# A change to a kernel

A Trainium2 kernel in Tile. Each change is traced through the code before it is run; then its result is given, and at the end why.

## The inputs

The reference program's inputs, by name, type and shape:

~~~text
x: float32 [128, 128, 512]
adj: float32 [128, 128]
L0_gnn_Wq: float32 [512, 512]
L0_gnn_Wk: float32 [512, 512]
L0_gnn_Wv: float32 [512, 512]
L1_gnn_Wq: float32 [512, 512]
L1_gnn_bq: float32 [512]
L1_gnn_Wk: float32 [512, 512]
L1_gnn_bk: float32 [512]
L1_gnn_Wv: float32 [512, 512]
L1_gnn_bv: float32 [512]
~~~

## The kernel

This version passes the check below.

~~~python
from contextlib import ExitStack
import concourse.bass as bass
import concourse.tile as tile
from concourse import mybir
from concourse.bass import ts
from concourse.masks import make_identity
from concourse._compat import with_exitstack
F32 = mybir.dt.float32
AF = mybir.ActivationFunctionType
ALU = mybir.AluOpType
AX = mybir.AxisListType
P = 128
G = 4
EPS = 1e-5
NEG = -1.0e9
@with_exitstack
def kernel_body(
    ctx: ExitStack,
    tc: tile.TileContext,
    x: bass.AP,
    adj: bass.AP,
    wq0: bass.AP,
    wk0: bass.AP,
    wv0: bass.AP,
    wq1: bass.AP,
    bq1: bass.AP,
    wk1: bass.AP,
    bk1: bass.AP,
    wv1: bass.AP,
    bv1: bass.AP,
    out: bass.AP,
):
    nc = tc.nc
    B, N, D = x.shape
    assert N == P and B % G == 0
    KD = D // P
    H, HD = 8, 64
    NH = KD
    NG = B // G
    HF = D // 2
    PSUM = bass.MemoryType.PSUM
    const = ctx.enter_context(tc.tile_pool(name="const", bufs=1))
    xpool = ctx.enter_context(tc.tile_pool(name="xpool", bufs=10))
    hpool = ctx.enter_context(tc.tile_pool(name="hpool", bufs=1))
    ppool = ctx.enter_context(tc.tile_pool(name="ppool", bufs=1))
    rpool = ctx.enter_context(tc.tile_pool(name="rpool", bufs=4))
    npool = ctx.enter_context(tc.tile_pool(name="npool", bufs=3))
    tpool = ctx.enter_context(tc.tile_pool(name="tpool", bufs=2))
    wpool = ctx.enter_context(tc.tile_pool(name="wpool", bufs=3))
    work = ctx.enter_context(tc.tile_pool(name="work", bufs=2))
    small = ctx.enter_context(tc.tile_pool(name="small", bufs=8))
    scratch = ctx.enter_context(
        tc.tile_pool(name="scratch", bufs=4, space=bass.MemoryType.DRAM)
    )
    ps_mm = ctx.enter_context(tc.tile_pool(name="ps_mm", bufs=4, space=PSUM))
    ps_s = ctx.enter_context(tc.tile_pool(name="ps_s", bufs=1, space=PSUM))
    ps_o = ctx.enter_context(tc.tile_pool(name="ps_o", bufs=2, space=PSUM))
    x_tiles = {}
    def load(g: int):
        for b in range(G):
            xb = xpool.tile([P, D], F32, tag="xb", name=f"xb_{g}_{b}")
            nc.sync.dma_start(xb, x[g * G + b])
            x_tiles[g, b] = xb
    load(0)
    ident = const.tile([P, P], F32, tag="ident", name="ident")
    make_identity(nc, ident)
    ones = const.tile([P, 1], F32, tag="ones", name="ones")
    nc.vector.memset(ones, 1.0)
    mhalf = const.tile([P, G], F32, tag="mhalf", name="mhalf")
    nc.vector.memset(mhalf, -0.5)
    W11, W21, W22, T1, T2, T3, T4N = range(7)
    wc = {
        n: const.tile([P, 7, 2, HF], F32, tag=f"wc_{n}", name=f"wc_{n}") for n in ("a", "v0", "q", "k", "v1")
    }
    def sums(n: str, w12, eng):
        c = wc[n]
        eng.tensor_tensor(c[:, T1], w12, c[:, W11], ALU.subtract)
        eng.tensor_tensor(c[:, T2], c[:, W22], c[:, T1], ALU.subtract)
        eng.tensor_tensor(c[:, T3], c[:, W22], w12, ALU.subtract)
        eng.tensor_tensor(c[:, T4N], c[:, W21], c[:, T2], ALU.subtract)
    raw = {}
    for name, w, tag in (("q", wq0, "pq"), ("k", wk0, "pk"), ("v", wv0, "pv0")):
        t = ppool.tile([P, KD, D], F32, tag=tag, name=f"raw_{name}")
        nc.scalar.dma_start(t, w.rearrange("(k p) d -> p k d", p=P))
        raw[name] = t
    adj_sb = const.tile([P, P], F32, tag="adj", name="adj_sb")
    nc.scalar.dma_start(adj_sb, adj)
    w12 = {}
    for name, w in (("q", wq1), ("k", wk1), ("v1", wv1)):
        wr = w.rearrange("(k p) d -> p k d", p=P)
        nc.scalar.dma_start(wc[name][:, W11 : W21 + 1].rearrange("p h k d -> p (h k) d"), wr[:, :, 0:HF])
        nc.scalar.dma_start(wc[name][:, W22], wr[:, 2:4, HF:D])
        w12[name] = rpool.tile([P, 2, HF], F32, tag="r", name=f"w12_{name}")
        nc.scalar.dma_start(w12[name], wr[:, 0:2, HF:D])
    bq_sb = const.tile([P, NH], F32, tag="bq", name="bq_sb")
    nc.gpsimd.dma_start(bq_sb, bq1.rearrange("(e p) -> p e", p=P))
    bk_sb = const.tile([P, NH], F32, tag="bk", name="bk_sb")
    nc.gpsimd.dma_start(bk_sb, bk1.rearrange("(e p) -> p e", p=P))
    bv_sb = const.tile([P, H * HD], F32, tag="bv", name="bv_sb")
    nc.gpsimd.dma_start(bv_sb, bv1.partition_broadcast(P))
    mask = const.tile([P, P], F32, tag="mask", name="mask")
    nc.vector.tensor_scalar(mask, adj_sb, 0.0, NEG, ALU.is_equal, ALU.mult)
    def place(n: str, m: int, ps, w12, copy):
        copy(wc[n][:, W11 if m < 2 else W21, m % 2, :], ps[:, 0:HF])
        copy(w12[:, m, :] if m < 2 else wc[n][:, W22, m % 2, :], ps[:, HF:D])
    a12 = npool.tile([P, 2, HF], F32, tag="e", name="a12")
    for m in range(KD):
        pa = ps_mm.tile([P, D], F32, tag="mm", name=f"pa_{m}")
        for k in range(KD):
            nc.tensor.matmul(
                pa, lhsT=raw["q"][:, k, ts(m, P)], rhs=raw["k"][:, k, :],
                start=(k == 0), stop=(k == KD - 1),
            )
        place("a", m, pa, a12, nc.vector.tensor_copy)
    sums("a", a12, nc.vector)
    v12 = npool.tile([P, 2, HF], F32, tag="e", name="v12")
    for m in range(KD):
        pt = ps_mm.tile([P, KD, P], F32, tag="mm", name=f"pwv_{m}")
        for k in range(KD):
            nc.tensor.transpose(pt[:, k, :], raw["v"][:, k, ts(m, P)], ident)
        place("v0", m, pt.rearrange("p k e -> p (k e)"), v12, nc.scalar.copy)
    sums("v0", v12, nc.gpsimd)
    SC = HD**-0.5
    nc.gpsimd.tensor_scalar(wc["q"][:, 0:3], wc["q"][:, 0:3], SC, None, ALU.mult)
    nc.gpsimd.tensor_scalar(w12["q"], w12["q"], SC, None, ALU.mult)
    nc.gpsimd.tensor_scalar(bq_sb, bq_sb, SC, None, ALU.mult)
    for n in ("q", "k", "v1"):
        sums(n, w12[n], nc.gpsimd)
    EN = mybir.EngineType
    TB, BK = 4, 32
    def move_blocks(src, n: int, name: str):
        f = 8 * BK // n
        d = scratch.tile([n, P, TB, f], F32, tag=f"d{n}", name=f"d_{name}")
        nc.sync.dma_start(d.rearrange("n p j f -> p n (j f)"), src.rearrange("p n j f -> p n (j f)"))
        u = tpool.tile([P, n * TB, f], F32, tag="u", name=f"u_{name}")
        dv = d.rearrange("n (i q) j f -> j q (n i) f", q=BK)
        for j in range(TB):
            nc.sync.dma_start(u[j * BK : (j + 1) * BK], dv[j])
        return u
    class Product:
        def __init__(self, layer, n: str, dest, turned: bool, bias=None, name: str = ""):
            self.h, self.c, self.dest, self.turned = layer, wc[n], dest, turned
            self.bias, self.name, self.ps, self.r = bias, name, {}, {}
        def quarter(self, i, j):
            if self.turned:
                return self.dest[:, 2 * j : 2 * j + 2, i * HF : (i + 1) * HF]
            return self.dest[:, 2 * i : 2 * i + 2, j * HF : (j + 1) * HF]
        def mm(self, bank: str, w: int, xs, first: bool):
            if first:
                self.ps[bank] = ps_mm.tile([P, 2, HF], F32, tag="mm", name=f"{self.name}_{bank}")
            ps = self.ps[bank]
            for m in range(2):
                for k in range(2):
                    ws, xk = self.c[:, w, k, :], xs[:, k, :]
                    lhsT, rhs = (ws[:, ts(m, P)], xk) if self.turned else (xk[:, ts(m, P)], ws)
                    nc.tensor.matmul(
                        ps[:, m, :], lhsT=lhsT, rhs=rhs,
                        start=first and m == 0 and k == 0, stop=k == 1, skip_group_check=True,
                    )
            return ps
        def copy(self, to, ps, j):
            if self.bias is None:
                nc.scalar.copy(to, ps)
            elif self.turned:
                for m in range(2):
                    nc.scalar.activation(
                        to[:, m, :], ps[:, m, :], AF.Identity,
                        bias=self.bias[:, 2 * j + m : 2 * j + m + 1],
                    )
            else:
                row = self.bias[:, j * HF : (j + 1) * HF]
                nc.vector.tensor_tensor(to, ps, row[:, None, :].to_broadcast([P, 2, HF]), ALU.add)
        def keep(self, key: str, ps, j):
            self.r[key] = rpool.tile([P, 2, HF], F32, tag="r", name=f"{self.name}_{key}")
            self.copy(self.r[key], ps, j)
        def add(self, i, j, ps, key: str):
            nc.vector.tensor_tensor(self.quarter(i, j), ps, self.r.pop(key), ALU.add)
        def P1(self):
            self.keep("r1", self.mm("x", W11, self.h.x11, True), 0)
        def P2(self):
            self.add(0, 0, self.mm("y", W21, self.h.x12, True), "r1")
        def P5(self):
            self.keep("r5", self.mm("z", T1, self.h.s[0], True), 1)
        def P6(self):
            self.keep("r2", self.mm("x", T2, self.h.s[1], False), 1)
        def P3(self):
            self.add(0, 1, self.mm("z", W22, self.h.s[3], False), "r2")
        def P7(self):
            self.add(1, 1, self.mm("x", T3, self.h.s[2], False), "r5")
        def P4(self):
            self.copy(self.quarter(1, 0), self.mm("x", T4N, self.h.x22, False), 0)
    class Layer:
        n: int
        def __init__(self, g: int):
            n, self.g = self.n, g
            self.mv = small.tile([P, G, 2], F32, tag=f"mv{n}", bufs=2, name=f"mv{n}_{g}")
            self.rstd = small.tile([P, G], F32, tag=f"rstd{n}", bufs=2, name=f"rstd{n}_{g}")
            self.shift = small.tile([P, G], F32, tag=f"shift{n}", bufs=2, name=f"shift{n}_{g}")
            self.half = {}
        def norm(self, b):
            n, g = self.n, self.g
            st = small.tile([P, 6], F32, tag=f"st{n}", name=f"st{n}_{g}_{b}")
            nc.vector.bn_stats(st, x_tiles[g, b])
            nc.vector.bn_aggr(self.mv[:, b, :], st)
            if b % 2:
                two = slice(b - 1, b + 1)
                mean, rstd, shift = self.mv[:, two, 0], self.rstd[:, two], self.shift[:, two]
                nc.gpsimd.tensor_scalar(rstd, self.mv[:, two, 1], EPS, None, ALU.add)
                nc.gpsimd.tensor_tensor(rstd, rstd, mhalf[:, 0:2], ALU.pow)
                nc.vector.scalar_tensor_tensor(shift, mean, -1.0, rstd, ALU.mult, ALU.mult)
        def turn(self, i):
            n, g = self.n, self.g
            hn = npool.tile([P, 2, TB, KD, BK], F32, tag="e", name=f"hn{n}_{g}_{i}")
            for r in range(2):
                b = 2 * i + r
                nc.scalar.activation(
                    hn[:, r], x_tiles[g, b].rearrange("p (k j q) -> p j k q", j=TB, q=BK), AF.Relu,
                    bias=self.shift[:, b : b + 1], scale=self.rstd[:, b : b + 1],
                )
            u = move_blocks(hn.rearrange("p n j k q -> p n j (k q)"), 2, f"h{n}_{g}_{i}")
            half = hpool.tile([P, KD, HF], F32, tag=f"h{n}{i}", name=f"h{n}_{g}_{i}")
            nc.vector.transpose(
                half.rearrange("p k (t i) -> p t k i", i=BK), u.rearrange("p t (k q) -> p t k q", q=BK)
            )
            self.half[i] = half
            if i == 0:
                self.x11, self.x12 = half[:, 0:2, :], half[:, 2:4, :]
            else:
                self.x21, self.x22 = half[:, 0:2, :], half[:, 2:4, :]
        def sums(self):
            n, g = self.n, self.g
            self.s = {
                i: hpool.tile([P, 2, HF], F32, tag=f"s{n}{i}", name=f"s{n}_{g}_{i}")
                for i in ((0, 1, 2, 3) if n == 0 else (0, 1, 3))
            }
            if n:
                self.s[2] = self.x21
            for i, u, v, op in (
                (0, self.x21, self.x22, ALU.add),
                (1, self.s[0], self.x11, ALU.subtract),
                (3, self.x12, self.s[1], ALU.subtract),
                (2, self.x11, self.x21, ALU.subtract),
            ):
                nc.vector.tensor_tensor(self.s[i], u, v, op)
        def turned(self, k, b):
            return self.half[b // 2][:, k, ts(b % 2, P)]
    class Layer0(Layer):
        n = 0
        def start(self):
            g = self.g
            self.gT = ppool.tile([P, KD, G * P], F32, tag="pgv", name=f"gT_{g}")
            self.v = ppool.tile([P, G, D], F32, tag="pv0", name=f"v0_{g}")
            self.G = Product(self, "a", self.gT, True, name=f"pg_{g}")
            self.V = Product(self, "v0", self.v, False, name=f"pv0_{g}")
        def R(self):
            pr = ps_o.tile([P, G, P], F32, tag="po", name=f"pr_{self.g}")
            for b in range(G):
                for k in range(KD):
                    nc.tensor.matmul(
                        pr[:, b, :], lhsT=self.turned(k, b), rhs=self.gT[:, k, ts(b, P)],
                        start=(k == 0), stop=(k == KD - 1),
                    )
            self.rel = work.tile([P, G, P], F32, tag="rel", bufs=1, name=f"rel_{self.g}")
            nc.vector.tensor_tensor(
                self.rel, pr, adj_sb[:, None, :].to_broadcast([P, G, P]), ALU.mult
            )
            self.sq = work.tile([P, G, P], F32, tag="sq", bufs=1, name=f"sq_{self.g}")
            nc.scalar.activation(self.sq, self.rel, AF.Square)
        def N(self):
            pn = ps_o.tile([P, G], F32, tag="po", name=f"pn_{self.g}")
            for b in range(G):
                nc.tensor.matmul(
                    pn[:, b : b + 1], lhsT=self.sq[:, b, :], rhs=ones, start=True, stop=True
                )
            self.rn = small.tile([P, G], F32, tag="rn", name=f"rn_{self.g}")
            nc.vector.tensor_copy(self.rn, pn)
            nc.gpsimd.tensor_tensor(self.rn, self.rn, mhalf, ALU.pow)
        def O(self, b):
            po = ps_o.tile([P, D], F32, tag="po", name=f"po0_{self.g}_{b}")
            nc.tensor.matmul(po, lhsT=self.rel[:, b, :], rhs=self.v[:, b, :], start=True, stop=True)
            xb = x_tiles[self.g, b]
            nc.vector.scalar_tensor_tensor(xb, po, self.rn[:, b : b + 1], xb, ALU.mult, ALU.add)
    class Layer1(Layer):
        n = 1
        def start(self):
            g = self.g
            self.qT = ppool.tile([P, NH, G * P], F32, tag="pq", name=f"qT_{g}")
            self.kT = ppool.tile([P, NH, G * P], F32, tag="pk", name=f"kT_{g}")
            self.Q = Product(self, "q", self.qT, True, bq_sb, name=f"pq_{g}")
            self.K = Product(self, "k", self.kT, True, bk_sb, name=f"pk_{g}")
            self.rs, self.wT = {}, {}
        def start_v(self):
            self.v = ppool.tile([P, G, D], F32, tag="pgv", name=f"v1_{self.g}")
            self.V = Product(self, "v1", self.v, False, bv_sb, name=f"pv1_{self.g}")
        def S(self, b):
            g = self.g
            pss = ps_s.tile([P, 2, NH, P], F32, tag="ps", name=f"pss_{g}_{b}")
            for k in range(NH):
                for r in range(2):
                    rows = slice(r * HD, (r + 1) * HD)
                    nc.tensor.matmul(
                        pss[:, r, k, :],
                        lhsT=self.qT[rows, k, ts(b, P)], rhs=self.kT[rows, k, ts(b, P)],
                        start=True, stop=True,
                    )
            sc = pss.rearrange("p r k j -> p (r k) j")
            nc.vector.tensor_tensor(sc, sc, mask[:, None, :].to_broadcast([P, H, P]), ALU.add)
            nmax = small.tile([P, H], F32, tag="nmax", bufs=2, name=f"nmax_{g}_{b}")
            nc.vector.tensor_reduce(nmax, sc, AX.X, ALU.max, negate=True)
            total = small.tile([P, H], F32, tag="total", bufs=2, name=f"total_{g}_{b}")
            e = npool.tile([P, TB, H, BK], F32, tag="e", name=f"e_{g}_{b}")
            for i in range(H):
                nc.scalar.activation(
                    e[:, :, i, :], sc[:, i, :].rearrange("p (j q) -> p j q", q=BK), AF.Exp,
                    bias=nmax[:, i : i + 1], accum_out=total[:, i : i + 1],
                )
            self.rs[b] = small.tile([P, H], F32, tag="rs", bufs=4, name=f"rs_{g}_{b}")
            nc.vector.reciprocal(self.rs[b], total)
            u = move_blocks(e.rearrange("p j h q -> p (j h q)").rearrange(
                "p (n j f) -> p n j f", n=1, j=TB), 1, f"w_{g}_{b}")
            self.wT[b] = wpool.tile([P, H, P], F32, tag="wT", name=f"wT_{g}_{b}")
            nc.vector.transpose(
                self.wT[b].rearrange("p h (t i) -> p t h i", i=BK),
                u.rearrange("p t (h q) -> p t h q", q=BK),
            )
        def A(self, b):
            g, wT, xb = self.g, self.wT.pop(b), x_tiles.pop((self.g, b))
            po = ps_o.tile([P, NH, 2, HD], F32, tag="po", name=f"po1_{g}_{b}")
            for k in range(NH):
                for r in range(2):
                    nc.tensor.matmul(
                        po[:, k, r, :],
                        lhsT=wT[:, r * NH + k, :], rhs=self.v[:, b, ts(2 * k + r, HD)],
                        start=True, stop=True,
                    )
            o = work.tile([P, NH, 2, HD], F32, tag="o", name=f"o_{g}_{b}")
            nc.vector.tensor_tensor(
                o, po,
                self.rs.pop(b).rearrange("p (r k) -> p k r", r=2)[:, :, :, None].to_broadcast(
                    [P, NH, 2, HD]
                ),
                ALU.mult,
            )
            nc.gpsimd.tensor_tensor(xb, xb, o.rearrange("p k r d -> p (k r d)"), ALU.add)
            nc.gpsimd.dma_start(out[g * G + b], xb)
    ORDER = """
        m.sums l.Q.P1 l.Q.P2 p.A2 l.Q.P5 l.Q.P6 l.Q.P3 p.A3 l.Q.P7 l.K.P1 l.Q.P4 l.K.P2 l.K.P5 l.K.P6
        l.K.P3 l.K.P7 m.start m.G.P1 l.K.P4 m.G.P2 l.S0 m.G.P5 m.G.P6 m.G.P3 m.G.P7 l.S1 m.V.P1
        m.G.P4 m.V.P2 m.R m.V.P5 m.N m.V.P6 l.S2 m.V.P3 m.V.P7 m.O0 m.O1 n.norm0 n.norm1 n.turn0
        m.V.P4 l.start_v l.V.P1 m.O2 m.O3 n.norm2 n.norm3 n.turn1 l.V.P2 l.S3 l.V.P5 l.V.P6
        l.V.P3 l.A0 l.V.P7 l.A1 l.V.P4 n.sums n.start
        f.norm0 f.norm1 f.norm2 f.norm3 f.turn0 f.turn1
    """.split()
    LAST = """
        l.Q.P1 p.A2 l.Q.P2 p.A3 l.Q.P5 l.Q.P6 l.Q.P3 l.Q.P7 l.K.P1 l.Q.P4 l.K.P2 l.K.P5 l.K.P6
        l.K.P3 l.K.P7 l.start_v l.V.P1 l.K.P4 l.S0 l.V.P2 l.V.P5 l.S1 l.V.P6 l.V.P3 l.V.P7
        l.S2 l.V.P4 l.A0 l.S3 l.A1 l.A2 l.A3
    """.split()
    def run(order, **who):
        for step in order:
            name, *path = step.split(".")
            at = who.get(name)
            if at is None:
                continue
            if len(path) == 2:
                getattr(getattr(at, path[0]), path[1])()
            elif path[0][-1].isdigit():
                getattr(at, path[0][:-1])(int(path[0][-1]))
            else:
                getattr(at, path[0])()
    with tc.manual_schedule(engines={EN.PE}):
        p, l, m = None, None, Layer0(0)
        for b in range(G):
            m.norm(b)
        m.turn(0)
        m.turn(1)
        for g in range(NG):
            if g + 1 < NG:
                load(g + 1)
            n = Layer1(g)
            f = Layer0(g + 1) if g + 1 < NG else None
            run(ORDER, p=p, l=l, m=m, n=n, f=f)
            p, l, m = l, n, f
        run(LAST, p=p, l=l)
_INS = [
    "x", "adj", "L0_gnn_Wq", "L0_gnn_Wk", "L0_gnn_Wv",
    "L1_gnn_Wq", "L1_gnn_bq", "L1_gnn_Wk", "L1_gnn_bk", "L1_gnn_Wv", "L1_gnn_bv",
]
def kernel(**inputs):
    import numpy as _np
    import concourse.bacc as _bacc
    import concourse.tile as _tile
    from concourse import mybir as _mybir
    from concourse.bass_utils import run_bass_kernel_spmd as _run
    nc = _bacc.Bacc("TRN2", target_bir_lowering=False, num_devices=1)
    arrays, args = {}, []
    for name in _INS:
        a = _np.ascontiguousarray(inputs[name])
        arrays[f"in_{name}_dram"] = a
        args.append(
            nc.dram_tensor(f"in_{name}_dram", a.shape, _mybir.dt.from_np(a.dtype), kind="ExternalInput").ap()
        )
    shape = inputs["x"].shape
    out = nc.dram_tensor("out_0_dram", shape, _mybir.dt.float32, kind="ExternalOutput").ap()
    with _tile.TileContext(nc) as tc:
        kernel_body(tc, *args, out)
    r = _run(nc, [arrays], core_ids=[0])
    return r.results[0]["out_0_dram"]
~~~

## The check

Each version is built for the chip and then run in the instruction-level simulator with its race detector on. The run must end, and the outputs must be finite and agree with the reference within bounds. A version can fail by a data race, a semaphore race, a deadlock, NaN or inf, wrong values, a read of memory that it has not written, or a refusal by the build. The simulator fills memory that was never written with NaN and refuses most reads of bytes that still belong to an earlier tile. Tile gives a tile its slot at its first write; tiles of one tag take their slots in the order in which the code first writes them, while other ready work may be reordered; a deadlock over slots is found when the kernel is built.

## Change 1, to the kernel above

~~~diff
--- before.py
+++ after.py
@@ -56,12 +56,12 @@
     ps_s = ctx.enter_context(tc.tile_pool(name="ps_s", bufs=1, space=PSUM))
     ps_o = ctx.enter_context(tc.tile_pool(name="ps_o", bufs=2, space=PSUM))
     x_tiles = {}
-    def load(g: int):
-        for b in range(G):
-            xb = xpool.tile([P, D], F32, tag="xb", name=f"xb_{g}_{b}")
-            nc.sync.dma_start(xb, x[g * G + b])
-            x_tiles[g, b] = xb
-    load(0)
+    def load(g: int, b: int, queue):
+        xb = xpool.tile([P, D], F32, tag="xb", name=f"xb_{g}_{b}")
+        queue.dma_start(xb, x[g * G + b])
+        x_tiles[g, b] = xb
+    for b in range(G):
+        load(0, b, nc.sync)
     ident = const.tile([P, P], F32, tag="ident", name="ident")
     make_identity(nc, ident)
     ones = const.tile([P, 1], F32, tag="ones", name="ones")
@@ -131,7 +131,7 @@
     def move_blocks(src, n: int, name: str):
         f = 8 * BK // n
         d = scratch.tile([n, P, TB, f], F32, tag=f"d{n}", name=f"d_{name}")
-        nc.sync.dma_start(d.rearrange("n p j f -> p n (j f)"), src.rearrange("p n j f -> p n (j f)"))
+        nc.scalar.dma_start(d.rearrange("n p j f -> p n (j f)"), src.rearrange("p n j f -> p n (j f)"))
         u = tpool.tile([P, n * TB, f], F32, tag="u", name=f"u_{name}")
         dv = d.rearrange("n (i q) j f -> j q (n i) f", q=BK)
         for j in range(TB):
@@ -197,6 +197,9 @@
             self.rstd = small.tile([P, G], F32, tag=f"rstd{n}", bufs=2, name=f"rstd{n}_{g}")
             self.shift = small.tile([P, G], F32, tag=f"shift{n}", bufs=2, name=f"shift{n}_{g}")
             self.half = {}
+        def load(self, b):
+            if self.g:
+                load(self.g, b, nc.gpsimd)
         def norm(self, b):
             n, g = self.n, self.g
             st = small.tile([P, 6], F32, tag=f"st{n}", name=f"st{n}_{g}_{b}")
@@ -344,15 +347,15 @@
             nc.gpsimd.tensor_tensor(xb, xb, o.rearrange("p k r d -> p (k r d)"), ALU.add)
             nc.gpsimd.dma_start(out[g * G + b], xb)
     ORDER = """
-        m.sums l.Q.P1 l.Q.P2 p.A2 l.Q.P5 l.Q.P6 l.Q.P3 p.A3 l.Q.P7 l.K.P1 l.Q.P4 l.K.P2 l.K.P5 l.K.P6
-        l.K.P3 l.K.P7 m.start m.G.P1 l.K.P4 m.G.P2 l.S0 m.G.P5 m.G.P6 m.G.P3 m.G.P7 l.S1 m.V.P1
+        l.Q.P1 m.load2 m.load3 l.Q.P2 l.K.P1 l.K.P2 p.A2 l.sums l.Q.P5 m.norm0 m.norm1 m.turn0
+        l.Q.P6 l.Q.P3 p.A3 l.Q.P7 m.norm2 m.norm3 m.turn1 l.K.P5 l.Q.P4 l.K.P6 l.K.P3 m.sums
+        l.K.P7 m.start m.G.P1 l.K.P4 m.G.P2 l.S0 m.G.P5 f.load0 f.load1 m.G.P6 m.G.P3 m.G.P7 l.S1 m.V.P1
         m.G.P4 m.V.P2 m.R m.V.P5 m.N m.V.P6 l.S2 m.V.P3 m.V.P7 m.O0 m.O1 n.norm0 n.norm1 n.turn0
-        m.V.P4 l.start_v l.V.P1 m.O2 m.O3 n.norm2 n.norm3 n.turn1 l.V.P2 l.S3 l.V.P5 l.V.P6
-        l.V.P3 l.A0 l.V.P7 l.A1 l.V.P4 n.sums n.start
-        f.norm0 f.norm1 f.norm2 f.norm3 f.turn0 f.turn1
+        m.V.P4 l.start_v l.V.P1 m.O2 m.O3 n.norm2 n.norm3 n.turn1 l.V.P2 l.V.P5 l.V.P6 l.S3
+        l.V.P3 l.A0 l.V.P7 l.A1 l.V.P4 n.start
     """.split()
     LAST = """
-        l.Q.P1 p.A2 l.Q.P2 p.A3 l.Q.P5 l.Q.P6 l.Q.P3 l.Q.P7 l.K.P1 l.Q.P4 l.K.P2 l.K.P5 l.K.P6
+        l.Q.P1 l.Q.P2 l.K.P1 l.K.P2 p.A2 l.sums l.Q.P5 l.Q.P6 l.Q.P3 p.A3 l.Q.P7 l.K.P5 l.Q.P4 l.K.P6
         l.K.P3 l.K.P7 l.start_v l.V.P1 l.K.P4 l.S0 l.V.P2 l.V.P5 l.S1 l.V.P6 l.V.P3 l.V.P7
         l.S2 l.V.P4 l.A0 l.S3 l.A1 l.A2 l.A3
     """.split()
@@ -368,15 +371,9 @@
                 getattr(at, path[0][:-1])(int(path[0][-1]))
             else:
                 getattr(at, path[0])()
-    with tc.manual_schedule(engines={EN.PE}):
+    with tc.manual_schedule(engines={EN.PE, EN.SP, EN.Pool}):
         p, l, m = None, None, Layer0(0)
-        for b in range(G):
-            m.norm(b)
-        m.turn(0)
-        m.turn(1)
         for g in range(NG):
-            if g + 1 < NG:
-                load(g + 1)
             n = Layer1(g)
             f = Layer0(g + 1) if g + 1 < NG else None
             run(ORDER, p=p, l=l, m=m, n=n, f=f)
~~~

### Trace

1. The diff in order.
 - `load` becomes one tile per call on a given queue (tag `xb`, 10 slots); group 0 stays on `nc.sync`.
 - `move_blocks` stores to DRAM tile `d` from `nc.scalar`; the four reads into `u` stay on `nc.sync`.
 - `Layer.load` is new and issues from `nc.gpsimd` when `self.g` is nonzero.
 - `ORDER` and `LAST` move loads, norms, turns, sums, K.P1/K.P2, K.P5 and S3, and `LAST` also p.A2 and p.A3. These touch, among others, tags `mm`, `r`, `xb`, `u`, `e`, `h*`, `s*`, `wT`, `pk`.
 - `manual_schedule` pins PE, SP and Pool; the loop preamble and the group load are removed.

2. Do names resolve? `m.load2` splits to `load2`, ends in a digit, and calls `load(2)`. Inside the method, `load(self.g, b, nc.gpsimd)` finds the enclosing function's `load`, since class scope is not searched from a method body. In trip 0, `if self.g:` skips m.load2/m.load3, whose tiles were loaded on `nc.sync`. `p` and `l` are None and skipped.

3. Is each layer's state set before it is read?
 - Trip 0: m.norm0/1, m.turn0 (sets x11, x12), m.norm2/3, m.turn1 (x21, x22), m.sums, m.start, m.G.P1.
 - Trip 1: m is the former f, with load0/1 issued in trip 0 and load2/3 near the start of trip 1, before m.norm0 and m.norm2.
 - `n.sums` is gone, replaced by `l.sums` in the next trip and in `LAST`. Before it only l.Q.P1, Q.P2, K.P1, K.P2 run, reading x11 and x12. The first use of `s` is Q.P5, after it. The in-place `self.s[2] = self.x21` overwrite comes last in sums and harms no later reader.

4. Are the product sequences intact? Q: P1 P2 P5 P6 P3 P7 P4. K: P1 P2 P5 P6 P3 P7 P4. G and V follow the same order, as do Q, K and V in `LAST`. Each `r` key is kept before its pop, and bank x opens at P1 with `start=first and m == 0 and k == 0`. The Trainium skill's PSUM page has such a start clear bits over the bank; K.P1 interleaves with Q but has its own bank, so Q's partial sums are not disturbed.

5. `mm`, 4 slots, PE in program order. Q.x, Q.y, K.x, K.y fill four. Q.P5 needs a fifth tile, z. Q.x lives until Q.P4, much later. Would that deadlock? Slots come from a free pool, and Q.y was released by P2's `add`, which needs r1 and the `pq` slot for qT, whose last readers stand earlier in code. So Q.z takes Q.y's slot. Then K.z takes K.y's. G.x takes Q.z's, free after Q.P3; G.y takes Q.x's, free after Q.P4. In `LAST`, V.x similarly finds Q.z or Q.x free. A strict rotation would have stopped here at Q.P5, but the pool allocates by what is free.

6. `r`, 4 slots. Setup holds three w12 tiles until the Pool sums that precede the block. Afterwards Q holds r5 and r2, both popped before K.P5 keeps K's r5. At most two are live, and Q.r1 and K.r1 go early.

7. `xb`, 10 slots, Pool in order. At f.load0 in trip g: l has 4, m has 4, and p's last two were released by A2 and A3 earlier in the trip; two loads make 10. Next trip, before m.load2: p has 2 left (A0, A1 ran last trip), l has 4, m has 2, so two more make 10. The freeing add and `nc.gpsimd.dma_start(out...)` always precede the load on Pool, and the load waits for that DMA's completion through Tile's semaphore. No wait points forward on Pool.

8. Tiles whose old reader comes after the new tile's writer in code: n.turn0 writes `h10` while l.V.P1/P2 still read the previous one; n.turn1 writes `h11`, still read by l.V.P7 and l.V.P4. Both DVE transposes must wait on PE. Does pinned SP close a cycle?
 - SP carries only `u` reads: ..., S2, n.turn0, n.turn1, l.S3, then next trip's m.turn0, m.turn1. `u` has 2 slots.
 - n.turn0 and n.turn1 hold both. S3's `u` needs n.turn0's, free after V.P2, which precedes S3 on PE.
 - n.turn1's is held until V.P4. Before V.P4 PE runs S3, V.P3, A0, V.P7, A1. A0 and A1 use wT0 and wT1, from S0 and S1; none needs a later `u`.
 - m.turn0's `u` then waits for S3's or n.turn1's slot, both released by work earlier in PE order.
 DVE is not pinned, so a held transpose need not block the V adds. No cycle results.

9. `wT`, 3 slots: wT3 waits for A0 to release wT0. Of slots, S3's matmuls need only `ps`, which is free once the DVE and ACT work of S2 has read it. A0 needs v quarters (0,0) and (0,1), from P2 and P3, both ahead. Next trip's S0 needs one free slot; A1, A2, A3 are ahead.

10. `pgv`: gT_g is first written at G.P2, after p.A2 and p.A3 read the older v1; v1 is first written at V.P2, after m.R read gT. `s0*`: the previous m's V.P7 is a trip earlier. `s1*`: the previous l's V readers also precede l.sums. `h0*`: m.R and m.V.P4 of the previous trip precede m.turn.

11. Pool against PE: Pool runs p.A2 add, m.norm0/1, p.A3 add, m.norm2/3, f loads, N's pow, n.norm0..3, A0, A1. Each wait is on work earlier in code. O0 to O3 need `rn`, whose pow follows m.N and precedes n.norm0. The two `po` slots drain through DVE in the same direction.

12. The store moved to ACT and the loads on SP: the two queues give no mutual order. The skill's DMA page says a DMA reading what another wrote must wait on its completion semaphore. `d` is a pool tile, and Tile generates the read-after-write wait for it, as it does `hn` to store and `u` to transpose. `e` tiles are freed by the store into `d`. The operands are plain float32 copies, legal for either queue, and no PSUM operand is new.

13. Space: no tile or pool changed size. Engine names SP and Pool are the enum style beside the used PE; the builder's handling of pinned DMA queues is not printed.

14. Weighing: no missing producer or data fault appears. The riskiest new access is Q.P5's bank z with Q.x, K.x and K.y taken, closed by `self.add(0, 0, ..., "r1")` freeing Q.y; next is pinned SP over two `u` slots, closed by V.P2 standing ahead of S3. The version is expected to pass, with deadlock the residual risk.

Verdict before the run: it passes the check (chance of passing: 84 in 100).

### Result

The version passed the check.

## Why change 1 passed

A near version deadlocked:

~~~text
DeadlockException: Deadlock detected!
Tile xb_2_2_532 (needed by I-533, InstDMACopy from kernel.py::61) is waiting for a slot of tag 'xb' of pool 'xpool' (bufs=10); all of that tag's slots are held by xb_0_0_96, xb_0_1_98, xb_0_2_100, xb_0_3_102, xb_1_0_104, xb_1_1_106, xb_1_2_291, xb_1_3_293, xb_2_0_367, xb_2_1_369.
If the tiles on a line above must be live at the same time, raise bufs= for their tag or give some of them another tag.
  line 405, in kernel: with _tile.TileContext(nc) as tc:
~~~

From that version to this one:

~~~diff
--- before.py
+++ after.py
@@ -61,6 +61,6 @@
         queue.dma_start(xb, x[g * G + b])
         x_tiles[g, b] = xb
-    for i in range(2 * G):
-        load(i // G, i % G, nc.sync)
+    for b in range(G):
+        load(0, b, nc.sync)
     ident = const.tile([P, P], F32, tag="ident", name="ident")
     make_identity(nc, ident)
@@ -199,5 +199,6 @@
             self.half = {}
         def load(self, b):
-            load(self.g, b, nc.gpsimd)
+            if self.g:
+                load(self.g, b, nc.gpsimd)
         def norm(self, b):
             n, g = self.n, self.g
@@ -347,7 +348,7 @@
             nc.gpsimd.dma_start(out[g * G + b], xb)
     ORDER = """
-        l.Q.P1 f.load2 f.load3 l.Q.P2 l.K.P1 l.K.P2 p.A2 l.sums l.Q.P5 m.norm0 m.norm1 m.turn0
+        l.Q.P1 m.load2 m.load3 l.Q.P2 l.K.P1 l.K.P2 p.A2 l.sums l.Q.P5 m.norm0 m.norm1 m.turn0
         l.Q.P6 l.Q.P3 p.A3 l.Q.P7 m.norm2 m.norm3 m.turn1 l.K.P5 l.Q.P4 l.K.P6 l.K.P3 m.sums
-        l.K.P7 m.start m.G.P1 l.K.P4 m.G.P2 l.S0 m.G.P5 e.load0 e.load1 m.G.P6 m.G.P3 m.G.P7 l.S1 m.V.P1
+        l.K.P7 m.start m.G.P1 l.K.P4 m.G.P2 l.S0 m.G.P5 f.load0 f.load1 m.G.P6 m.G.P3 m.G.P7 l.S1 m.V.P1
         m.G.P4 m.V.P2 m.R m.V.P5 m.N m.V.P6 l.S2 m.V.P3 m.V.P7 m.O0 m.O1 n.norm0 n.norm1 n.turn0
         m.V.P4 l.start_v l.V.P1 m.O2 m.O3 n.norm2 n.norm3 n.turn1 l.V.P2 l.V.P5 l.V.P6 l.S3
@@ -372,14 +373,10 @@
                 getattr(at, path[0])()
     with tc.manual_schedule(engines={EN.PE, EN.SP, EN.Pool}):
-        p, l, m, f = None, None, Layer0(0), Layer0(1)
-        for b in range(G):
-            m.norm(b)
-        m.turn(0)
-        m.turn(1)
+        p, l, m = None, None, Layer0(0)
         for g in range(NG):
             n = Layer1(g)
-            e = Layer0(g + 2) if g + 2 < NG else None
-            run(ORDER, p=p, l=l, m=m, n=n, f=f, e=e)
-            p, l, m, f = l, n, f, e
+            f = Layer0(g + 1) if g + 1 < NG else None
+            run(ORDER, p=p, l=l, m=m, n=n, f=f)
+            p, l, m = l, n, f
         run(LAST, p=p, l=l)
 _INS = [
~~~

The change holds because `xb` never needs more than its 10 slots, and every slot is freed earlier in Pool's pinned order than the load that takes it. At `m.load2 m.load3`, p holds two tiles (its A0 and A1 ran in the previous trip), l four and m two, so the loads make 10. At `f.load0 f.load1`, `p.A2` and `p.A3` stand ahead; l holds four and m four, so two more make 10.

The near version looked one group further ahead: `f.load2 f.load3` for the next group and `e.load0 e.load1` with `e = Layer0(g + 2)`. In its trip 0 the e loads bring in xb_2_0_367 and xb_2_1_369. At the head of trip 1, f is group 2, l is group 0 and m is group 1. The ten holders named are four of group 0, four of group 1 and those two; xb_2_2_532 is the eleventh.

The first release among those ten, by group 0's A0, comes late in trip 1, behind that load in Pool's order. The message states the rule: all slots of the tag are held. The cure is the shorter distance: `f = Layer0(g + 1)` with `m.load2 m.load3`, and only four tiles loaded at setup by `load(0, b, nc.sync)`.

On a chip. No chip run of this version is shown, and a pass in the simulator leaves that open.

The trace in hindsight. The forecast was right. Step 7 decided it: its counts of 10 at `f.load0` and before `m.load2` recount correctly, and it puts each freeing store ahead of the load on Pool. Step 11's Pool list starts at "p.A2 add, m.norm0/1" and leaves out `m.load2 m.load3`, which stand at its head; step 7 covers them. Step 14 names bank z and the two `u` slots as the riskiest places; the near run broke at `xb`, which step 7 had closed. The recounts of `mm`, `r`, `u` and `wT` in steps 5, 6, 8 and 9 stand, and the pass settles those slot doubts for the build. Step 13 leaves the builder's handling of pinned queues open; this build accepted it.

To carry over. When prefetch loads move within an order pinned on one engine, count the live tiles of their tag at each load over consecutive trips, and check that the instruction freeing the slot stands earlier on that engine or, if it is on another engine, does not wait for work behind the load.
